# A change to a kernel

A Trainium2 kernel in raw Bass. Each change is traced through the code before it is run; then its result is given, and at the end why.

## The inputs

The reference program's inputs, by name, type and shape:

~~~text
L0_attn_x: float32 [8, 256, 128]
L0_attn_norm_w: float32 [128]
L0_attn_Wq: float32 [128, 128]
L0_attn_bq: float32 [128]
L0_attn_Wk: float32 [128, 128]
L0_attn_bk: float32 [128]
L0_attn_Wv: float32 [128, 128]
L0_attn_bv: float32 [128]
L0_attn_Wo: float32 [128, 128]
L0_attn_bo: float32 [128]
L0_ffn_w_gate: float32 [128, 8]
L0_ffn_b_gate: float32 [8]
L0_ffn_W1: float32 [8, 128, 512]
L0_ffn_b1: float32 [8, 512]
L0_ffn_W2: float32 [8, 512, 128]
L0_ffn_b2: float32 [8, 128]
~~~

## The kernel

This version passes the check below. Parts that the changes do not touch are left out, as marked.

~~~python
from contextlib import ExitStack
import numpy as np
import concourse.bass as bass
from concourse import mybir
F32 = mybir.dt.float32
BF16 = mybir.dt.bfloat16
I32 = mybir.dt.int32
U32 = mybir.dt.uint32
ALU = mybir.AluOpType
ACT = mybir.ActivationFunctionType
AX = mybir.AxisListType
P = 128
D = 128
B, T = 8, 256
NT = B * T // P
NQ = NT // 4
NE, HID = 8, 512
HC = HID // P
NS = NT + NE - 1
WCOLS = HID + HC + D
ECOLS = WCOLS + HC * D
SPL = 3
AHEAD = 5
NOTOK = NT * P
NH, HD = 16, 8
NPAIR = NH // 2
BLK = 6
JROWS = BLK * HD
SROWS = 2 * JROWS
MROW = SROWS
KROWS = MROW + 3
LN_EPS, RMS_EPS = 1e-5, 1e-6
NEG = -1e30
SCALE = 1.0 / float(np.sqrt(np.float32(HD)))
C_ID, C_UP, C_MS, C_ONE, C_J, C_REV, C_T = 0, 128, 256, 384, 512, 528, 536
C_MHALF = C_T + NS
C_PLACE = C_MHALF + 4
C_TOK = C_PLACE + P
C_LANE = C_TOK + NT
C_SELF = C_LANE + 1
C_END = C_SELF + NS
def constants():
# ... lines 43 to 49 left out
    c[:, C_REV:C_REV + NE] = NE - np.arange(NE)
    c[:, C_T:C_T + NS] = np.arange(NS)
    c[:, C_MHALF:C_MHALF + 4] = -0.5
    c[:, C_PLACE:C_PLACE + P] = i
# ... lines 54 to 57 left out
def build(nc, x_in, wqkvo, cols_in, rows_in, w_gate, experts_in, const_in, out):
    ctx = ExitStack()
    with ctx:
        def sb(name, shape, dt=F32):
            return ctx.enter_context(nc.sbuf_tensor(name, shape, dt))
        def sem(name):
            return ctx.enter_context(nc.semaphore(name))
        def sems(name, n):
            return [sem(f"{name}{i}") for i in range(n)]
        bank = [ctx.enter_context(nc.psum_tensor(f"bank{i}", [P, 512], F32)) for i in range(8)]
        x = sb("x", [P, NT, D])
        xn = sb("xn", [P, NT, D])
        cst = sb("cst", [P, C_END])
        cb = sb("cb", [P, C_J], BF16)
        wt = sb("wt", [P, 4, D])
        cols = sb("cols", [P, 3])
        rows = sb("rows", [P, 4 * D])
        experts = sb("experts", [P, NE, ECOLS])
        wg = sb("wg", [D, NE])
        ident = cst[:, C_ID:C_ID + P]
        ident_b = cb[:, C_ID:C_ID + P]
        norm_w, bv, bo = (rows[:, i * D:(i + 1) * D] for i in range(3))
        b_gate = rows[:, 3 * D:3 * D + NE]
        st6 = sb("st6", [P, NT, 6])
        mv = sb("mv", [P, NT, 2])
        vs = sb("vs", [P, NT])
        rs = sb("rs", [P, NT])
        gT = sb("gT", [P, 2, 512])
        lg = sb("lg", [P, NT, NE])
        sh = sb("sh", [P, NT, NE])
        ex = sb("ex", [P, NT, NE])
        mx = sb("mx", [P, NT])
        den = sb("den", [P, NT])
        pr = sb("pr", [P, NT])
        oh = sb("oh", [P, NT, NE])
        pick = sb("pick", [P, NT, NE])
        best = sb("best", [P, NT])
        onehot = sb("onehot", [P, NT, NE], BF16)
        before = sb("before", [P, NE, NT])
# ... lines 97 to 108 left out
        tilei = sb("tilei", [P, NT], I32)
        tilef = sb("tilef", [P, NT])
        lane = sb("lane", [P, NT])
        dlane = sb("dlane", [P, NT])
        dtile = sb("dtile", [P, NT])
        hot = sb("hot", [P, NT, NS])
        hot_tile = sb("hot_tile", [P, NT, 2, NS], BF16)
        hot_lane = sb("hot_lane", [P, NT, P], BF16)
        tokf = sb("tokf", [P, NS])
# ... lines 118 to 134 left out
        va = sb("va", [P, 2, 2, NH, 32])
        qz = [sb(f"qz{i}", [P, 2, 2, 4, T], BF16) for i in range(2)]
        ks = [sb(f"ks{i}", [P, NPAIR, T], BF16) for i in range(2)]
        mh = sb("mh", [P, 2, 2, 2, 4])
        mr = sb("mr", [P, 2, 2, 8])
# ... lines 140 to 147 left out
        xn_d = nc.dram_tensor("xn_d", [NOTOK + 1, D], F32, kind="Internal").ap()
        y_d = nc.dram_tensor("y_d", [NOTOK + NS * P, D], F32, kind="Internal").ap()
        sp_d = nc.dram_tensor("sp_d", [B * 2 * BLK * P, T], BF16, kind="Internal").ap()
# ... lines 151 to 154 left out
        zero_s = sem("zero_set")
        cb_s = sem("const_bf16")
        notok_s = sem("no_token_row_zeroed")
        static_s = sem("static_buffers_set")
        final_s = sems("out_written", NQ)
        ln_st = sems("ln_stats", 3)
        ln_mv = sems("ln_meanvar", 3)
        ln_vs = sems("ln_shifted_var", 3)
        ln_rs = sems("ln_scale", 3)
        ln_xn = sems("ln_normalised", 3)
        g_T = sems("gate_transposed", 2)
        g_Tc = sems("gate_transpose_copied", 2)
        g_lg = sems("gate_logits", 2)
        r_ch = sems("route_chain", 2)
        r_sh = sems("route_shifted", 2)
        r_ex = sems("route_exp", 2)
        r_oh = sems("route_onehot", 2)
        r_cnt = sems("route_counts", 2)
        r_te = sems("route_tile_experts", 2)
        r_hi = sems("route_hot_tile", 2)
        r_lo = sems("route_hot_lane", 2)
        r_inv = sems("route_inverse", 2)
        r_tok = sems("route_tokens", 2)
        xn_st = sems("xn_stored", 2)
        e_all = sem("experts_loaded")
        e_w = sems("expert_weights_copied", 2)
        e_xs = [sems(f"tile_gathered{f}_", 4) for f in range(2)]
        e_T = sems("sorted_transposed", 2)
        e_Tc = sems("sorted_transpose_copied", 2)
# ... lines 184 to 224 left out
        def need(eng, s, n):
            if not isinstance(n, int) or n > 0:
                eng.wait_ge(s, n)
        MM_BANK = dict(skip_group_check=True)
# ... lines 229 to 231 left out
        def _(sp):
            xv = x_in.rearrange("(t p) d -> p t d", p=P)
            for q in range(NQ):
                sp.dma_start(x[:, 4 * q:4 * q + 4, :], xv[:, 4 * q:4 * q + 4, :]).then_inc(x_in_s[q], 16)
                if q == 0:
                    sp.dma_start(cst[:, :], const_in).then_inc(cst_s, 16)
            sp.dma_start(wg[:, :], w_gate).then_inc(gate_s, 16)
            sp.dma_start(rows[:, :], rows_in.partition_broadcast(P)).then_inc(gate_s, 16)
            sp.dma_start(wt[:, :, :], wqkvo).then_inc(attw_s, 16)
            sp.dma_start(cols[:, :], cols_in).then_inc(attw_s, 16)
            for e in range(NE):
                sp.dma_start(experts[:, e, :], experts_in[e * P:(e + 1) * P, :]).then_inc(e_all, 16)
            sp.wait_ge(zero_s, 1)
            sp.dma_start(xn_d[NOTOK:NOTOK + 1, :], zero[0:1, :]).then_inc(notok_s, 16)
            def tok_view(dram, q):
                return dram[4 * q * P:4 * (q + 1) * P, :].rearrange("(t p) d -> p t d", p=P)
            def xn_stores(f):
                for q in range(NQ):
                    sp.wait_ge(ln_xn[2 * f], q + 1)
                    sp.dma_start(tok_view(xn_d, q), xn[:, 4 * q:4 * q + 4, :]).then_inc(xn_st[f], 16)
            def y_loads(f):
                for k in range(4):
                    sp.wait_ge(e_st[f][k], 16 * ((NS - k + 3) // 4))
                for q in range(NQ):
                    sp.dma_start(yg[:, 4 * q:4 * q + 4, :], tok_view(y_d, q)).then_inc(y_ld[f][q], 16)
            def split_stores(q):
                sp.wait_ge(q_spl, q + 1)
                for b in (2 * q, 2 * q + 1):
                    toks = slice(b % 2 * T, (b % 2 + 1) * T)
                    for t, first, last in ((0, spl[:, q % SPL, 0:1, 0, toks].broadcast_to((P, 3, T)),
                                            spl[:, q % SPL, 1:4, 0, toks]),
                                           (1, spl[:, q % SPL, 1:4, 1, toks], spl[:, q % SPL, 0:3, 1, toks])):
                        dst = sp_d[(2 * b + t) * t_rows:(2 * b + t + 1) * t_rows, :].rearrange(
                            "(c r) n -> r c n", c=BLK)
                        sp.dma_start(dst[:, 0:3, :], first).then_inc(q_std[q], 16)
                        sp.dma_start(dst[:, 3:6, :], last).then_inc(q_std[q], 16)
            def stack_load(b, k, half):
                r0 = b * (2 * t_rows) if isinstance(b, int) else sp.snap(b * (2 * t_rows))
                need(sp, a_st, 12 * (b - 2) + 6 * half + 6)
                for j in range(2):
                    rows_j = slice(JROWS * j, JROWS * (j + 1))
                    for t, buf in ((0, qz[k][rows_j, half, j, :, :]),
                                   (1, ks[k][rows_j, 4 * half:4 * half + 4, :])):
                        src = sp_d[bass.ds(r0 + t * t_rows, t_rows), :].rearrange("(c g r) n -> c g (r n)", c=BLK, g=4)
                        sp.dma_start(buf, src[:, 2 * half + j, :]).then_inc(a_stk[k][half], 16)
            def max_rows(b, k, half):
                sp.wait_ge(a_mtc, 2 * b + half + 1)
                sp.dma_start(qz[k][MROW:MROW + 3, half, :, :, :].rearrange("s j i n -> s (j i n)"), mT[:, half, :]
                             ).then_inc(a_m[half], 16)
            xn_stores(0)
            y_loads(0)
            sp.wait_ge(static_s, 8)
            split_stores(0)
            sp.wait_ge(q_std[0], 128)
            for b in range(2):
                for half in range(2):
                    stack_load(b, b, half)
                split_stores(b + 1)
            def step(b, bh, k, half, more):
                if half == 0:
                    max_rows(b, k, 1)
                elif more >= 1:
                    max_rows(b + 1, 1 - k, 0)
                if more >= 2:
                    stack_load(b + 2, k, half)
            max_rows(0, 0, 0)
            split_stores(NQ - 1)
            for q in range(1, NQ):
                sp.wait_ge(q_std[q], 128)
            for half in range(2):
                step(0, 0, 0, half, 2)
            with sp.Fori(0, 2) as i:
                for half in range(2):
                    step(2 * i + 1, i, 1, half, 2)
# ... lines 306 to 313 left out
            for q in range(NQ):
                sp.wait_ge(comb[1], q + 1)
                sp.dma_start(ov[:, 4 * q:4 * q + 4, :], x[:, 4 * q:4 * q + 4, :]).then_inc(final_s[q], 16)
            for q in range(NQ):
                sp.wait_ge(final_s[q], 16)
        @block.gpsimd
        def _(pool):
            pool.memset(zero[:, :], 0.0).then_inc(zero_s, 1)
            def ln_scale(n, q):
                tiles = slice(4 * q, 4 * q + 4)
                mul, add = (1.0 + RMS_EPS, RMS_EPS * LN_EPS) if n == 1 else (1.0, LN_EPS)
                pool.wait_ge(ln_mv[n], q + 1)
                pool.tensor_scalar(vs[:, tiles], mv[:, tiles, 1], mul, add, ALU.mult, ALU.add
                                   ).then_inc(ln_vs[n], 1)
                pool.wait_ge(ln_vs[n], q + 1)
                pool.tensor_tensor(rs[:, tiles], vs[:, tiles], cst[:, C_MHALF:C_MHALF + 4], ALU.pow
                                   ).then_inc(ln_rs[n], 1)
            def expert_tiles(f):
                def gather(t):
                    need(pool, e_T[f], t - 3)
                    pool.indirect_dma_start(xs_sb[:, t % 4, :], None, xn_d[:, :],
                                            bass.IndirectOffsetOnAxis(ap=tok_g[:, t:t + 1], axis=0)
                                            ).then_inc(e_xs[f][t % 4], 16)
                def scatter(t):
                    pool.wait_ge(e_yc[f], t + 1)
                    pool.indirect_dma_start(y_d[:, :], bass.IndirectOffsetOnAxis(ap=tok_s[:, t:t + 1], axis=0),
                                            ys_sb[:, t % 4, :], None).then_inc(e_st[f][t % 4], 16)
                pool.wait_ge(xn_st[f], 16 * NQ)
                if f == 0:
                    pool.wait_ge(notok_s, 16)
                pool.wait_ge(r_tok[f], 2)
                for t in range(AHEAD):
                    gather(t)
                for t in range(NS):
                    if t + AHEAD < NS:
                        gather(t + AHEAD)
                    scatter(t)
            pool.wait_ge(cst_s, 16)
            for q in range(NQ):
                ln_scale(0, q)
            for k in range(2):
                pool.memset(qz[k][:, :, :, :, :], 0.0).then_inc(static_s, 1)
                pool.memset(ks[k][:, :, :], 0.0).then_inc(static_s, 1)
            pool.memset(va[:, :, :, :, :], 0.0).then_inc(static_s, 1)
            pool.wait_ge(static_s, 5)
            for k in range(2):
                pool.memset(ks[k][96:128, :, :], -1.0).then_inc(static_s, 1)
                pool.wait_ge(static_s, 6 + k)
            pool.memset(va[:, :, :, :, HD:HD + 1], 1.0).then_inc(static_s, 1)
            expert_tiles(0)
            def residual(q):
                tiles = slice(4 * q, 4 * q + 4)
                bc = lambda row: row.unsqueeze(1).broadcast_to((P, 4, D))
                pool.wait_ge(ln_xn[1], q + 1)
                if q > 0:
                    pool.wait_ge(q_res, 3 * q)
                pool.tensor_tensor(res[:, :, :], xn[:, tiles, :], bc(norm_w), ALU.mult).then_inc(q_res, 1)
                pool.wait_ge(q_res, 3 * q + 1)
                pool.tensor_tensor(res[:, :, :], res[:, :, :], bc(bo), ALU.add).then_inc(q_res, 1)
                pool.wait_ge(q_res, 3 * q + 2)
                pool.tensor_tensor(x[:, tiles, :], x[:, tiles, :], res[:, :, :], ALU.add).then_inc(q_res, 1)
            ln_scale(1, 0)
            for q in range(1, NQ):
                ln_scale(1, q)
# ... lines 378 to 394 left out
            def mask(b, half, pp, late):
                pool.wait_ge(a_e, 12 * b + 6 * half + 3 * pp + 2 + late)
                n = 2 * pp + late
                need(pool, a_pm, 8 * b + 4 * half + n - 3)
                pool.tensor_tensor(turn[:, n:n + 1], zero[:, 0:1], zero[:, 0:1], ALU.add)
                if late:
                    p_ = pT[:, 3 * pp + 2, :].rearrange("p (h n) -> p h n", h=4)
                else:
                    p_ = pT[:, 3 * pp:3 * pp + 2, :].rearrange("p u (j n) -> p (u j) n", j=2)[:, :, 0:P]
                pool.affine_select(out=p_, in_=p_, pattern=[[0, 4], [1, P]], compare_op=ALU.is_ge, fill=0.0,
                                   base=0, channel_multiplier=-1).then_inc(a_pm, 1)
            def step(b, half, more=True):
                if half == 0:
                    max_split(b, 1)
                elif more:
                    max_split(b + 1, 0)
                for n in range(4):
                    mask(b, half, n // 2, n % 2)
                    if not more and half == 0 and n < NQ - 1:
                        ln_scale(2, n)
            max_split(0, 0)
            for half in range(2):
                step(0, half)
            with pool.Fori(0, 3) as i:
                for k in range(2):
                    for half in range(2):
                        step(2 * i + 1 + k, half)
            for half in range(2):
                step(7, half, more=False)
            ln_scale(2, NQ - 1)
            expert_tiles(1)
        @block.scalar
        def _(act):
            def gate_copy(f, q):
                act.wait_ge(g_T[f], q + 1)
                if q >= 2:
                    act.wait_ge(g_lg[f], q - 1)
                act.copy(gT[:, q % 2, :], bank[q % 2][:, :]).then_inc(g_Tc[f], 1)
            def route_exp(f):
                act.wait_ge(r_sh[f], 1)
                act.activation(ex[:, :, :], sh[:, :, :], ACT.Exp).then_inc(r_ex[f], 1)
            def expert_tiles(f):
                def copy_T(t, par):
                    act.wait_ge(e_T[f], t + 1)
                    need(act, e_h[f], t - 1)
                    act.copy(xsT[:, par, :], bank[par][:, 0:P]).then_inc(e_Tc[f], 1)
                def relu(t, par, k):
                    act.wait_ge(e_h[f], t + 1)
                    need(act, e_y[f], t - 1)
                    for c in range(2):
                        mm = act.activation(hT[:, par, c, :], bank[2 + 2 * par][:, c * P:(c + 1) * P], ACT.Relu,
                                            bias=ew[:, k, HID + c:HID + c + 1])
                    mm.then_inc(e_ha[f], 1)
                def step(t, k, do_T=True, do_h=True):
                    if do_T:
                        copy_T(t + 2, k % 2)
                    if do_h:
                        relu(t + 1, (k + 1) % 2, (k + 1) % 4)
                copy_T(0, 0)
                copy_T(1, 1)
                relu(0, 0, 0)
                for k in range(4):
                    step(k, k)
                with act.Fori(1, NS // 4) as i:
                    for k in range(4):
                        step(4 * i + k, k)
                for t in range(NS // 4 * 4, NS):
                    step(t, t % 4, do_T=t + 2 < NS, do_h=t + 1 < NS)
            for q in range(NQ):
                gate_copy(0, q)
            route_exp(0)
            expert_tiles(0)
            act.wait_ge(attw_s, 32)
            def quad_copy(q):
                act.wait_ge(q_T, q + 1)
                need(act, q_v, q - 1)
                act.copy(xnT[:, q % 2, :], bank[q % 2][:, :]).then_inc(q_Tc, 1)
            def quad_split1(q):
                act.wait_ge(q_qk, q + 1)
                if q >= SPL:
                    act.wait_ge(q_std[q - SPL], 128)
                for t in range(2):
                    mm = act.activation(spl[:, q % SPL, 0, t, :], bank[2 + 2 * (q % 2) + t][:, :], ACT.Identity,
                                        bias=cols[:, t:t + 1])
                mm.then_inc(q_s1, 1)
            def quad_split2(q):
                act.wait_ge(q_r, q + 1)
                act.copy(spl[:, q % SPL, 1, :, :], qkr[:, q % 2, :, :]).then_inc(q_s2, 1)
            for q in range(NQ):
                quad_copy(q)
                if q > 0:
                    quad_split2(q - 1)
                quad_split1(q)
            quad_split2(NQ - 1)
            def exp_unit(b, half, u):
                n = 12 * b + 6 * half + u
                act.wait_ge(a_st, n + 1)
                need(act, a_pv, 4 * (2 * b + half - 1) + (1, 1, 2, 3, 3, 4)[u]
                     if not isinstance(b, int) or 2 * b + half > 0 else 0)
                act.activation(pT[:, u, :], bank[2 + u % 2][:, :], ACT.Exp, scale=SCALE
                               ).then_inc(a_e, 1)
            def max_copy(b, half):
                act.wait_ge(a_mt, 2 * b + half + 1)
                need(act, a_m[half], 16 * b)
                act.copy(mT[:, half, :], bank[6][0:24, 0:P].bitcast(BF16)).then_inc(a_mtc, 1)
            def out_copy(b, half):
                act.wait_ge(a_pv, 4 * (2 * b + half) + 4)
                need(act, a_oT, 2 * b)
                act.copy(oT[half][:, :, :], bank[4 + half][:, :].rearrange("p (g n) -> p g n", g=2)
                         ).then_inc(a_ot, 1)
            def step(b, half, more, first=False):
                for u in range(6):
                    exp_unit(b, half, u)
                    if u == 2:
                        if half == 0:
                            max_copy(b, 1)
                        elif more:
                            max_copy(b + 1, 0)
                    if u == 3 and not (first and half == 0):
                        out_copy(b if half else b - 1, 1 - half)
                    if u == 3 and half == 1 and not first:
                        act.wait_ge(a_aT, b)
                        act.copy(anT[:, :], bank[7][:, 0:T]).then_inc(a_aTc, 1)
            max_copy(0, 0)
            for half in range(2):
                step(0, half, True, first=True)
            with act.Fori(0, 3) as i:
                for k in range(2):
                    for half in range(2):
                        step(2 * i + 1 + k, half, True)
            for half in range(2):
                step(7, half, False)
            out_copy(7, 1)
            gate_copy(1, 0)
            gate_copy(1, 1)
            act.wait_ge(a_aT, B)
            act.copy(anT[:, :], bank[7][:, 0:T]).then_inc(a_aTc, 1)
            gate_copy(1, 2)
            gate_copy(1, 3)
            route_exp(1)
            expert_tiles(1)
        @block.vector
        def _(dve):
            def ln_stats(n, q):
                if n == 0:
                    dve.wait_ge(x_in_s[q], 16)
                elif n == 1:
                    dve.wait_ge(comb[0], q + 1)
                for t in range(4 * q, 4 * q + 4):
                    i1 = dve.bn_stats(st6[:, t, :], x[:, t, :])
                i1.then_inc(ln_st[n], 1)
                dve.wait_ge(ln_st[n], q + 1)
                for t in range(4 * q, 4 * q + 4):
                    i1 = dve.bn_aggr(mv[:, t, :], st6[:, t, :])
                i1.then_inc(ln_mv[n], 1)
            def ln_apply(n, q):
                dve.wait_ge(ln_rs[n], q + 1)
                for t in range(4 * q, 4 * q + 4):
                    i1 = dve.tensor_scalar(xn[:, t, :], x[:, t, :], mv[:, t, 0:1], rs[:, t:t + 1],
                                           ALU.subtract, ALU.mult)
                i1.then_inc(ln_xn[n], 1)
            def layernorm(n):
                ln_stats(n, 0)
                for q in range(1, NQ):
                    ln_stats(n, q)
                    ln_apply(n, q - 1)
                ln_apply(n, NQ - 1)
            def route(f):
                for q in range(NQ):
                    dve.wait_ge(g_lg[f], q + 1)
                    i1 = dve.tensor_tensor(lg[:, 4 * q:4 * q + 4, :],
                                           bank[2 + q][:, 0:4 * NE].rearrange("p (t e) -> p t e", t=4),
                                           b_gate.unsqueeze(1).broadcast_to((P, 4, NE)), ALU.add)
                n = [0]
                def chain(ins):
                    n[0] += 1
                    ins.then_inc(r_ch[f], 1)
                    dve.wait_ge(r_ch[f], n[0])
                chain(i1)
                chain(dve.tensor_reduce(mx[:, :], lg[:, :, :], AX.X, ALU.max))
                mxb = mx[:, :].unsqueeze(2).broadcast_to((P, NT, NE))
                dve.tensor_tensor(sh[:, :, :], lg[:, :, :], mxb, ALU.subtract).then_inc(r_sh[f], 1)
                chain(dve.tensor_tensor(oh[:, :, :], lg[:, :, :], mxb, ALU.is_equal))
                chain(dve.tensor_tensor(pick[:, :, :], oh[:, :, :],
                                        cst[:, C_REV:C_REV + NE].unsqueeze(1).broadcast_to((P, NT, NE)), ALU.mult))
                chain(dve.tensor_reduce(best[:, :], pick[:, :, :], AX.X, ALU.max))
                dve.tensor_tensor(onehot[:, :, :], pick[:, :, :],
                                  best[:, :].unsqueeze(2).broadcast_to((P, NT, NE)), ALU.is_equal
                                  ).then_inc(r_oh[f], 1)
                dve.wait_ge(r_cnt[f], 1)
                inside = bank[6][:, 0:P].rearrange("p (t e) -> p t e", t=NT)
                total = bank[6][:, P:2 * P].rearrange("p (t e) -> p e t", t=NT)
                chain(dve.tensor_copy(before[:, :, 1:NT], total[:, :, 0:NT - 1]))
                chain(dve.tensor_tensor_scan(base[:, :, :].rearrange("p e t -> p (e t)"),
                                             keep[:, :, :].rearrange("p e t -> p (e t)"),
                                             before[:, :, :].rearrange("p e t -> p (e t)"),
                                             0.0, ALU.mult, ALU.add))
                chain(dve.tensor_tensor(cnt[:, :], base[:, :, NT - 1], total[:, :, NT - 1], ALU.add))
                chain(dve.tensor_tensor(gtj[:, :, :], cnt[:, :].unsqueeze(2).broadcast_to((P, NE, NT)),
                                        cst[:, C_J:C_J + NT].unsqueeze(1).broadcast_to((P, NE, NT)), ALU.is_gt))
                chain(dve.tensor_reduce(ntl[:, :], gtj[:, :, :], AX.X, ALU.add))
                chain(dve.tensor_tensor_scan(endt[:, :], ones8[:, :], ntl[:, :], 0.0, ALU.mult, ALU.add))
                chain(dve.tensor_tensor(begt[:, :], endt[:, :], ntl[:, :], ALU.subtract))
                chain(dve.scalar_tensor_tensor(slotb[:, :, :], begt[:, :].unsqueeze(2).broadcast_to((P, NE, NT)),
                                               float(P), base[:, :, :], ALU.mult, ALU.add))
                chain(dve.tensor_tensor(slotm[:, :, :], inside,
                                        slotb[:, :, :].rearrange("p e t -> p t e"), ALU.add))
                chain(dve.tensor_tensor(slotm[:, :, :], slotm[:, :, :], onehot[:, :, :], ALU.mult))
                chain(dve.tensor_reduce(slotf[:, :], slotm[:, :, :], AX.X, ALU.add))
                chain(dve.tensor_copy(sloti[:, :], slotf[:, :]))
                chain(dve.tensor_scalar(tilei[:, :], sloti[:, :], 7, None, ALU.logical_shift_right))
                chain(dve.tensor_copy(tilef[:, :], tilei[:, :]))
                chain(dve.scalar_tensor_tensor(lane[:, :], tilef[:, :], -float(P), slotf[:, :], ALU.mult, ALU.add))
                dve.tensor_tensor(dlane[:, :], cst[:, C_LANE:C_LANE + 1].broadcast_to((P, NT)), lane[:, :],
                                  ALU.subtract)
                dve.scalar_tensor_tensor(dtile[:, :], tilef[:, :], -float(P), cst[:, C_TOK:C_TOK + NT],
                                         ALU.mult, ALU.add)
                chain(dve.tensor_tensor(hot[:, :, :], tilef[:, :].unsqueeze(2).broadcast_to((P, NT, NS)),
                                        cst[:, C_T:C_T + NS].unsqueeze(1).broadcast_to((P, NT, NS)), ALU.is_equal))
                for part, d in enumerate((dlane, dtile)):
                    i1 = dve.tensor_tensor(hot_tile[:, :, part, :], hot[:, :, :],
                                           d[:, :].unsqueeze(2).broadcast_to((P, NT, NS)), ALU.mult)
                i1.then_inc(r_hi[f], 1)
                for q in range(NQ):
                    dve.tensor_tensor(hot_lane[:, 4 * q:4 * q + 4, :],
                                      lane[:, 4 * q:4 * q + 4].unsqueeze(2).broadcast_to((P, 4, P)),
                                      cst[:, C_PLACE:C_PLACE + P].unsqueeze(1).broadcast_to((P, 4, P)), ALU.is_equal
                                      ).then_inc(r_lo[f], 1)
                chain(dve.tensor_tensor(geq[:, :, :], cst[:, C_T:C_T + NS].unsqueeze(2).broadcast_to((P, NS, NE)),
                                        endt[:, :].unsqueeze(1).broadcast_to((P, NS, NE)), ALU.is_ge))
                chain(dve.tensor_reduce(tef[:, :], geq[:, :, :], AX.X, ALU.add))
                dve.tensor_scalar(te[:, :], tef[:, :], float(NE - 1), None, ALU.min).then_inc(r_te[f], 1)
                dve.wait_ge(r_ex[f], 1)
                chain(dve.tensor_reduce(den[:, :], ex[:, :, :], AX.X, ALU.add))
                chain(dve.reciprocal(mx[:, :], den[:, :]))
                chain(dve.tensor_scalar(pr[:, :], mx[:, :], 0.5, None, ALU.mult))
                dve.wait_ge(r_inv[f], 1)
                chain(dve.tensor_tensor(tokf[:, :], bank[7][:, 0:NS], cst[:, C_SELF:C_END], ALU.add))
                chain(dve.tensor_tensor(tokf[:, :], bank[7][:, NS:2 * NS], tokf[:, :], ALU.add))
                dve.tensor_scalar(tok_g[:, :], tokf[:, :], float(NOTOK), None, ALU.min).then_inc(r_tok[f], 1)
                dve.tensor_copy(tok_s[:, :], tokf[:, :]).then_inc(r_tok[f], 1)
            def expert_tiles(f):
                def relu(t, par, k):
                    dve.wait_ge(e_h[f], t + 1)
                    need(dve, e_y[f], t - 1)
                    for c in range(2, HC):
                        i1 = dve.tensor_scalar(hT[:, par, c, :], bank[3 + 2 * par][:, (c - 2) * P:(c - 1) * P],
                                               ew[:, k, HID + c:HID + c + 1], 0.0,
                                               ALU.add, ALU.max)
                    i1.then_inc(e_hd[f], 1)
                def weights(t, k):
                    e = dve.value_load(te[0:1, bass.ds(t, 1)], min_val=0, max_val=NE - 1)
                    need(dve, e_yc[f], t - 3)
                    dve.tensor_scalar(ew[:, k, :], experts[:, bass.ds(e, 1), 0:WCOLS].rearrange("p a c -> p (a c)"),
                                      1.0, None, ALU.mult).then_inc(e_w[f], 1)
                def out_copy(t, i, k):
                    dve.wait_ge(e_y[f], t + 1)
                    need(dve, e_st[f][k], 16 * i)
                    dve.tensor_tensor(ys_sb[:, k, :], bank[6 + k % 2][:, 0:D], ew[:, k, HID + HC:WCOLS], ALU.add
                                      ).then_inc(e_yc[f], 1)
                def step(t, i, k, do_w=True, do_h=True):
                    if do_h:
                        relu(t + 1, (k + 1) % 2, (k + 1) % 4)
                    out_copy(t, i, k)
                    if do_w:
                        weights(t + 3, (k + 3) % 4)
                dve.wait_ge(r_te[f], 1)
                dve.wait_ge(e_all, 16 * NE)
                weights(0, 0)
                weights(1, 1)
                weights(2, 2)
                relu(0, 0, 0)
                for k in range(4):
                    step(k, 0, k)
                with dve.Fori(1, NS // 4) as i:
                    for k in range(4):
                        step(4 * i + k, i, k)
                for t in range(NS // 4 * 4, NS):
                    step(t, NS // 4, t % 4, do_w=t + 3 < NS, do_h=t + 1 < NS)
            def combine(f, q):
                dve.wait_ge(y_ld[f][q], 16)
                for t in range(4 * q, 4 * q + 4):
                    i1 = dve.scalar_tensor_tensor(x[:, t, :], yg[:, t, :], pr[:, t:t + 1], x[:, t, :],
                                                  ALU.mult, ALU.add)
                i1.then_inc(comb[f], 1)
            dve.wait_ge(cst_s, 16)
            dve.tensor_copy(cb[:, :], cst[:, 0:C_J]).then_inc(cb_s, 1)
            dve.memset(keep[:, :, :], 1.0).then_inc(cb_s, 1)
            dve.memset(before[:, :, 0:1], 0.0)
# ... lines 684 to 688 left out
            dve.wait_ge(attw_s, 32)
            dve.tensor_scalar(wt[:, 0:3, :], wt[:, 0:3, :], cols[:, 2:3], None, ALU.mult).then_inc(w_nw, 1)
            route(0)
            expert_tiles(0)
            def quad_rest(q):
                par = q % 2
                dve.wait_ge(q_v, q + 1)
                dve.tensor_tensor(v[:, 4 * q:4 * q + 4, :], bank[6 + par][:, :].rearrange("p (t d) -> p t d", t=4),
                                  bv.unsqueeze(1).broadcast_to((P, 4, D)), ALU.add).then_inc(q_vc, 1)
                dve.wait_ge(q_s1, q + 1)
                need(dve, q_spl, q - 1)
                for t in range(2):
                    i1 = dve.scalar_tensor_tensor(qkr[:, par, t, :], bank[2 + 2 * par + t][:, :], cols[:, t:t + 1],
                                                  spl[:, q % SPL, 0, t, :], ALU.add, ALU.subtract)
                i1.then_inc(q_r, 1)
            def quad_split3(q):
                par = q % 2
                dve.wait_ge(q_s2, q + 1)
                dve.tensor_copy(spl[:, q % SPL, 2, 1, :], spl[:, q % SPL, 0, 1, :])
                dve.tensor_copy(spl[:, q % SPL, 2, 0, :], spl[:, q % SPL, 1, 0, :])
                dve.tensor_tensor(spl[:, q % SPL, 3, :, :], qkr[:, par, :, :], spl[:, q % SPL, 1, :, :],
                                  ALU.subtract).then_inc(q_spl, 1)
            for q in range(NQ + 2):
# ... lines 712 to 716 left out
                if q < NQ:
                    ln_apply(1, q)
                if 1 <= q <= NQ:
                    quad_rest(q - 1)
# ... lines 721 to 733 left out
            def v_spread(b, k):
                need(dve, a_pv, 8 * (b - 1))
                dve.tensor_scalar(va[:, k, :, :, 0:HD], v[:, bass.ds(2 * b, 2), :].rearrange(
                    "p t (h d) -> p t h d", h=NH), 1.0, None, ALU.mult).then_inc(a_va, 1)
            def normalise(b, qt):
                dve.wait_ge(a_oT, 2 * b + qt + 1)
                o = bank[7 - qt][:, :].rearrange("p (g j c) -> p g j c", g=NPAIR, j=2)
                dve.reciprocal(rl[:, qt, :, :], o[:, :, :, HD]).then_inc(a_rl, 1)
                dve.wait_ge(a_rl, 2 * b + qt + 1)
                dve.tensor_tensor(an[:, qt, :].rearrange("p (j g d) -> p g j d", j=2, g=NPAIR), o[:, :, :, 0:HD],
                                  rl[:, qt, :, :].unsqueeze(3).broadcast_to((P, NPAIR, 2, HD)), ALU.mult
                                  ).then_inc(a_an, 1)
            def add_out(b):
                dve.wait_ge(a_wo, b + 1)
                dve.tensor_tensor(x[:, bass.ds(2 * b, 2), :],
                                  bank[7][:, 0:2 * D].rearrange("p (t d) -> p t d", t=2),
                                  x[:, bass.ds(2 * b, 2), :], ALU.add).then_inc(a_x, 1)
            def step(b, k, half, more, first=False):
                for u in range(6):
                    if more:
                        max_unit(b + 1, half, u)
                    if more and half == 0 and u == 2:
                        v_spread(b + 1, 1 - k)
                    if not first:
                        if half == 0 and u == 5:
                            normalise(b - 1, 0)
                        if half == 1 and u == 0:
                            normalise(b - 1, 1)
                        if half == 1 and u == 5:
                            add_out(b - 1)
            dve.wait_ge(static_s, 8)
            dve.wait_ge(q_vc, NQ)
            v_spread(0, 0)
            for half in range(2):
                for u in range(6):
                    max_unit(0, half, u)
            for half in range(2):
                step(0, 0, half, True, first=True)
            dve.wait_ge(q_res, 3 * NQ)
            with dve.Fori(0, 3) as i:
# ... lines 774 to 778 left out
            ln_stats(2, 1)
            ln_apply(2, 0)
            normalise(6, 0)
            normalise(6, 1)
            ln_stats(2, 2)
            ln_apply(2, 1)
            add_out(6)
            ln_apply(2, 2)
            normalise(7, 0)
            normalise(7, 1)
            add_out(7)
            dve.wait_ge(a_x, B)
            ln_stats(2, 3)
            ln_apply(2, 3)
            route(1)
            expert_tiles(1)
            for q in range(NQ):
                combine(1, q)
        @block.tensor
        def _(pe):
            pe.wait_ge(cst_s, 16)
            def gate_turn(f, q):
                pe.wait_ge(ln_xn[2 * f], q + 1)
                if q >= 2:
                    pe.wait_ge(g_Tc[f], q - 1)
                for t in range(4):
                    mm = pe.transpose(bank[q % 2][:, t * P:(t + 1) * P], xn[:, 4 * q + t, :], ident)
                mm.then_inc(g_T[f], 1)
            def logits(f, q):
                pe.wait_ge(g_Tc[f], q + 1)
                for t in range(4):
                    mm = pe.matmul(bank[2 + q][:, t * NE:(t + 1) * NE], gT[:, q % 2, t * P:(t + 1) * P], wg[:, :],
                                   start=True, stop=True)
                mm.then_inc(g_lg[f], 1)
            def count_and_invert(f):
# ... lines 814 to 816 left out
                pe.matmul(bank[6][:, P:2 * P], cb[:, C_ONE:C_ONE + P], oh_, start=True, stop=True
                          ).then_inc(r_cnt[f], 1)
                pe.wait_ge(r_hi[f], 1)
                for t in range(NT):
                    if t % 4 == 0:
                        pe.wait_ge(r_lo[f], t // 4 + 1)
                    mm = pe.matmul(bank[7][:, 0:2 * NS], hot_lane[:, t, :],
                                   hot_tile[:, t, :, :].rearrange("p n s -> p (n s)"),
                                   start=(t == 0), stop=(t == NT - 1))
                mm.then_inc(r_inv[f], 1)
            def expert_tiles(f):
                def turn(t, i, k):
                    pe.wait_ge(e_xs[f][k], 16 * (i + 1))
                    need(pe, e_Tc[f], t - 1)
                    pe.transpose(bank[k % 2][:, 0:P], xs_sb[:, k, :], ident).then_inc(e_T[f], 1)
                def hidden(t, i, k):
                    pe.wait_ge(e_Tc[f], t + 1)
                    pe.wait_ge(e_w[f], t + 1)
                    need(pe, e_ha[f], t - 1)
                    need(pe, e_hd[f], t - 1)
                    for c in range(HC):
                        mm = pe.matmul(bank[2 + 2 * (k % 2) + c // 2][:, (c % 2) * P:(c % 2 + 1) * P],
                                       ew[:, k, c * P:(c + 1) * P], xsT[:, k % 2, :], start=True, stop=True)
                    mm.then_inc(e_h[f], 1)
                def output(t, k):
                    e = pe.value_load(te[0:1, bass.ds(t, 1)], min_val=0, max_val=NE - 1)
                    pe.wait_ge(e_ha[f], t + 1)
                    pe.wait_ge(e_hd[f], t + 1)
                    need(pe, e_yc[f], t - 1)
                    for c in range(HC):
                        mm = pe.matmul(bank[6 + k % 2][:, 0:D], hT[:, k % 2, c, :],
                                       experts[:, bass.ds(e, 1), WCOLS + c * D:WCOLS + (c + 1) * D].rearrange("p a c -> p (a c)"), start=(c == 0), stop=(c == HC - 1))
                    mm.then_inc(e_y[f], 1)
                def step(t, i, k, do_T=True, do_h=True):
                    if do_T:
                        turn(t + 2, i + (k + 2) // 4, (k + 2) % 4)
                    if do_h:
                        hidden(t + 1, i + (k + 1) // 4, (k + 1) % 4)
                    output(t, k)
                turn(0, 0, 0)
                turn(1, 0, 1)
                hidden(0, 0, 0)
                for k in range(4):
                    step(k, 0, k)
                with pe.Fori(1, NS // 4) as i:
                    for k in range(4):
                        step(4 * i + k, i, k)
                for t in range(NS // 4 * 4, NS):
                    step(t, NS // 4, t % 4, do_T=t + 2 < NS, do_h=t + 1 < NS)
# ... lines 866 to 868 left out
            for q in range(NQ):
                if q + 1 < NQ:
                    gate_turn(0, q + 1)
                logits(0, q)
            count_and_invert(0)
            expert_tiles(0)
            pe.wait_ge(w_nw, 1)
            def quad_turn(q):
                pe.wait_ge(ln_xn[1], q + 1)
                need(pe, q_Tc, q - 1)
                for t in range(4):
                    mm = pe.transpose(bank[q % 2][:, t * P:(t + 1) * P], xn[:, 4 * q + t, :], ident)
                mm.then_inc(q_T, 1)
            def quad_qk(q):
                pe.wait_ge(q_Tc, q + 1)
                need(pe, q_r, q - 1)
                for t in range(2):
                    mm = pe.matmul(bank[2 + 2 * (q % 2) + t][:, :], wt[:, t, :], xnT[:, q % 2, :],
                                   start=True, stop=True)
                mm.then_inc(q_qk, 1)
            def quad_v(q):
                need(pe, q_vc, q - 1)
                for t in range(4):
                    mm = pe.matmul(bank[6 + q % 2][:, t * D:(t + 1) * D], xnT[:, q % 2, t * P:(t + 1) * P],
                                   wt[:, 2, :], start=True, stop=True)
                mm.then_inc(q_v, 1)
# ... lines 895 to 903 left out
            def scores_q(b, bh, k, half, u):
# ... lines 905 to 909 left out
                if w < 2:
                    pair = 4 * half + 2 * pp + w
                    ov = o[:, :].rearrange("p (j n) -> p j n", j=2)
                    pe.matmul(ov[:, :, P:T], ident_b, maskS.unsqueeze(1).broadcast_to((P, 2, P)),
                              start=True, stop=False, **MM_BANK)
                    for j in range(2):
                        mm = pe.matmul(ov[:, j, :], qz[k][0:SROWS, half, j, pair - 4 * half, P:T], ks[k][0:SROWS, pair, :],
                                       start=False, stop=True, **MM_BANK)
                else:
                    ov = o[:, :].rearrange("p (h n) -> p h n", h=4)
                    pe.matmul(ov, ident_b, maskS.unsqueeze(1).broadcast_to((P, 4, P)),
                              start=True, stop=False, **MM_BANK)
                    for h in range(4):
                        pair = 4 * half + 2 * pp + h // 2
                        mm = pe.matmul(ov[:, h, :], qz[k][0:SROWS, half, h % 2, pair - 4 * half, 0:P], ks[k][0:SROWS, pair, 0:P],
                                       start=False, stop=True, **MM_BANK)
                mm.then_inc(a_s, 1)
            def scores_k(b, k, half, u):
# ... lines 928 to 932 left out
                if w < 2:
                    pair = 4 * half + 2 * pp + w
                    ov = o[:, :].rearrange("p (j n) -> p j n", j=2)
                    mm = pe.matmul(ov, ks[k][0:KROWS, pair, 0:P], qz[k][0:KROWS, half, :, pair - 4 * half, :],
                                   start=True, stop=True, **MM_BANK)
                else:
                    ov = o[:, :].rearrange("p (i j n) -> p i j n", i=2, j=2)
                    for i in range(2):
                        pair = 4 * half + 2 * pp + i
                        mm = pe.matmul(ov[:, i, :, :], ks[k][0:KROWS, pair, P:T], qz[k][0:KROWS, half, :, pair - 4 * half, P:T],
                                       start=True, stop=True, **MM_BANK)
                mm.then_inc(a_st, 1)
# ... lines 945 to 960 left out
            def turn_max(b, half):
                pe.wait_ge(a_mb, 2 * b + half + 1)
                o = bank[6][0:24, 0:P].bitcast(BF16)
                for qt in range(2):
                    mm = pe.transpose(o[:, qt * P:(qt + 1) * P],
                                      mb[:, half, qt, :, :].rearrange("p s h -> p (s h)"), ident_b)
                mm.then_inc(a_mt, 1)
            def turn_out(b, qt):
                pe.wait_ge(a_ot, 2 * b + 2)
                for g in range(4):
                    mm = pe.transpose(bank[7 - qt][:, g * P:(g + 1) * P], oT[g // 2][:, g % 2, qt * P:(qt + 1) * P],
                                      ident)
                mm.then_inc(a_oT, 1)
            def turn_norm(b):
                pe.wait_ge(a_an, 2 * b + 2)
                for qt in range(2):
                    mm = pe.transpose(bank[7][:, qt * P:(qt + 1) * P], an[:, qt, :], ident)
                mm.then_inc(a_aT, 1)
            def project(b):
                pe.wait_ge(a_aTc, b + 1)
                for qt in range(2):
                    mm = pe.matmul(bank[7][:, qt * D:(qt + 1) * D], anT[:, qt * P:(qt + 1) * P], wt[:, 3, :],
                                   start=True, stop=True)
                mm.then_inc(a_wo, 1)
            def step(b, bh, k, half, more, first=False):
                for u in range(6):
                    scores_k(b, k, half, u)
                    if more:
                        scores_q(b + 1, bh, 1 - k, half, u)
                    if u < 2 and half:
                        pv(b, k, 0, 1, u)
                    elif u < 2 and not first:
                        pv(b - 1, 1 - k, 1, 1, u)
                    if u == 2:
                        if half == 0:
                            if not first:
                                pe.wait_ge(a_mtc, 2 * b + 1)
                            turn_max(b, 1)
                        elif more:
                            if not first:
                                pe.wait_ge(a_an, 2 * b)
                            pe.wait_ge(a_mtc, 2 * b + 2)
                            turn_max(b + 1, 0)
                    if u == 3 or u == 4:
                        pv(b, k, half, 0, u - 3)
                    if half == 0 and not first:
                        if u == 4:
                            need(pe, a_x, b - 1)
                            turn_out(b - 1, 0)
                        if u == 5:
                            pe.wait_ge(a_mtc, 2 * b + 2)
                            turn_out(b - 1, 1)
                    if half == 1 and not first:
                        if u == 2:
                            turn_norm(b - 1)
                        if u == 4:
                            project(b - 1)
# ... lines 1018 to 1052 left out
_INS = ["x", "wqkvo", "cols", "rows", "w_gate", "experts", "const"]
def kernel(L0_attn_x, L0_attn_norm_w, L0_attn_Wq, L0_attn_bq, L0_attn_Wk, L0_attn_bk, L0_attn_Wv, L0_attn_bv,
# ... lines 1055 to 1075 left out
    args = [nc.dram_tensor(n, a.shape, mybir.dt.from_np(a.dtype), kind="ExternalInput").ap()
            for n, a in arrays.items()]
    out = nc.dram_tensor("out_0", (B * T, D), F32, kind="ExternalOutput").ap()
# ... lines 1079 to 1082 left out
~~~

## The check

Each version is built for the chip and then run in the instruction-level simulator with its race detector on. The run must end, and the outputs must be finite and agree with the reference within bounds. A version can fail by a data race, a semaphore race, a deadlock, NaN or inf, wrong values, a read of memory that it has not written, or a refusal by the build. The simulator fills memory that was never written with NaN and refuses most reads of bytes that still belong to an earlier tile.

## Change 1, to the kernel above

~~~diff
--- before.py
+++ after.py
@@ -81,6 +81,7 @@
         st6 = sb("st6", [P, NT, 6])
         mv = sb("mv", [P, NT, 2])
         vs = sb("vs", [P, NT])
+        nb = sb("nb", [P, NT])
         rs = sb("rs", [P, NT])
         gT = sb("gT", [P, 2, 512])
         lg = sb("lg", [P, NT, NE])
@@ -161,6 +162,8 @@
         ln_mv = sems("ln_meanvar", 3)
         ln_vs = sems("ln_shifted_var", 3)
         ln_rs = sems("ln_scale", 3)
+        ln_nb = sems("ln_bias", 3)
+        ln_xa = sems("ln_normalised_act", 3)
         ln_xn = sems("ln_normalised", 3)
         g_T = sems("gate_transposed", 2)
         g_Tc = sems("gate_transpose_copied", 2)
@@ -171,6 +174,7 @@
         r_oh = sems("route_onehot", 2)
         r_cnt = sems("route_counts", 2)
         r_te = sems("route_tile_experts", 2)
+        r_hot = sems("route_tile_equal", 2)
         r_hi = sems("route_hot_tile", 2)
         r_lo = sems("route_hot_lane", 2)
         r_inv = sems("route_inverse", 2)
@@ -248,6 +252,7 @@
             def xn_stores(f):
                 for q in range(NQ):
                     sp.wait_ge(ln_xn[2 * f], q + 1)
+                    sp.wait_ge(ln_xa[2 * f], q + 1)
                     sp.dma_start(tok_view(xn_d, q), xn[:, 4 * q:4 * q + 4, :]).then_inc(xn_st[f], 16)
             def y_loads(f):
                 for k in range(4):
@@ -280,7 +285,7 @@
                              ).then_inc(a_m[half], 16)
             xn_stores(0)
             y_loads(0)
-            sp.wait_ge(static_s, 8)
+            sp.wait_ge(static_s, 6)
             split_stores(0)
             sp.wait_ge(q_std[0], 128)
             for b in range(2):
@@ -328,6 +333,12 @@
                 pool.wait_ge(ln_vs[n], q + 1)
                 pool.tensor_tensor(rs[:, tiles], vs[:, tiles], cst[:, C_MHALF:C_MHALF + 4], ALU.pow
                                    ).then_inc(ln_rs[n], 1)
+            def hot_tiles(f):
+                pool.wait_ge(r_hot[f], 1)
+                for part, d in enumerate((dlane, dtile)):
+                    i1 = pool.tensor_tensor(hot_tile[:, :, part, :], hot[:, :, :],
+                                            d[:, :].unsqueeze(2).broadcast_to((P, NT, NS)), ALU.mult)
+                i1.then_inc(r_hi[f], 1)
             def expert_tiles(f):
                 def gather(t):
                     need(pool, e_T[f], t - 3)
@@ -352,19 +363,19 @@
             for q in range(NQ):
                 ln_scale(0, q)
             for k in range(2):
-                pool.memset(qz[k][:, :, :, :, :], 0.0).then_inc(static_s, 1)
-                pool.memset(ks[k][:, :, :], 0.0).then_inc(static_s, 1)
+                pool.memset(qz[k][:, :, :, :, :].rearrange("p h j i n -> p (h j i n)").bitcast(F32), 0.0
+                            ).then_inc(static_s, 1)
+                pool.memset(ks[k][:, :, :], -1.0).then_inc(static_s, 1)
             pool.memset(va[:, :, :, :, :], 0.0).then_inc(static_s, 1)
             pool.wait_ge(static_s, 5)
-            for k in range(2):
-                pool.memset(ks[k][96:128, :, :], -1.0).then_inc(static_s, 1)
-                pool.wait_ge(static_s, 6 + k)
             pool.memset(va[:, :, :, :, HD:HD + 1], 1.0).then_inc(static_s, 1)
+            hot_tiles(0)
             expert_tiles(0)
             def residual(q):
                 tiles = slice(4 * q, 4 * q + 4)
                 bc = lambda row: row.unsqueeze(1).broadcast_to((P, 4, D))
                 pool.wait_ge(ln_xn[1], q + 1)
+                pool.wait_ge(ln_xa[1], q + 1)
                 if q > 0:
                     pool.wait_ge(q_res, 3 * q)
                 pool.tensor_tensor(res[:, :, :], xn[:, tiles, :], bc(norm_w), ALU.mult).then_inc(q_res, 1)
@@ -422,9 +433,16 @@
             for half in range(2):
                 step(7, half, more=False)
             ln_scale(2, NQ - 1)
+            hot_tiles(1)
             expert_tiles(1)
         @block.scalar
         def _(act):
+            def ln_apply(n, q):
+                act.wait_ge(ln_nb[n], q + 1)
+                for t in range(4 * q + 2, 4 * q + 4):
+                    i1 = act.activation(xn[:, t, :], x[:, t, :], ACT.Identity, bias=nb[:, t:t + 1],
+                                        scale=rs[:, t:t + 1])
+                i1.then_inc(ln_xa[n], 1)
             def gate_copy(f, q):
                 act.wait_ge(g_T[f], q + 1)
                 if q >= 2:
@@ -461,7 +479,10 @@
                 for t in range(NS // 4 * 4, NS):
                     step(t, t % 4, do_T=t + 2 < NS, do_h=t + 1 < NS)
             for q in range(NQ):
-                gate_copy(0, q)
+                ln_apply(0, q)
+                if q > 0:
+                    gate_copy(0, q - 1)
+            gate_copy(0, NQ - 1)
             route_exp(0)
             expert_tiles(0)
             act.wait_ge(attw_s, 32)
@@ -481,6 +502,7 @@
                 act.wait_ge(q_r, q + 1)
                 act.copy(spl[:, q % SPL, 1, :, :], qkr[:, q % 2, :, :]).then_inc(q_s2, 1)
             for q in range(NQ):
+                ln_apply(1, q)
                 quad_copy(q)
                 if q > 0:
                     quad_split2(q - 1)
@@ -522,14 +544,17 @@
                 for k in range(2):
                     for half in range(2):
                         step(2 * i + 1 + k, half, True)
-            for half in range(2):
-                step(7, half, False)
+            step(7, 0, False)
+            for q in range(NQ - 1):
+                ln_apply(2, q)
+            step(7, 1, False)
             out_copy(7, 1)
             gate_copy(1, 0)
             gate_copy(1, 1)
             act.wait_ge(a_aT, B)
             act.copy(anT[:, :], bank[7][:, 0:T]).then_inc(a_aTc, 1)
             gate_copy(1, 2)
+            ln_apply(2, 3)
             gate_copy(1, 3)
             route_exp(1)
             expert_tiles(1)
@@ -549,7 +574,9 @@
                 i1.then_inc(ln_mv[n], 1)
             def ln_apply(n, q):
                 dve.wait_ge(ln_rs[n], q + 1)
-                for t in range(4 * q, 4 * q + 4):
+                dve.scalar_tensor_tensor(nb[:, 4 * q:4 * q + 4], mv[:, 4 * q:4 * q + 4, 0], -1.0,
+                                         rs[:, 4 * q:4 * q + 4], ALU.mult, ALU.mult).then_inc(ln_nb[n], 1)
+                for t in range(4 * q, 4 * q + 2):
                     i1 = dve.tensor_scalar(xn[:, t, :], x[:, t, :], mv[:, t, 0:1], rs[:, t:t + 1],
                                            ALU.subtract, ALU.mult)
                 i1.then_inc(ln_xn[n], 1)
@@ -609,12 +636,9 @@
                                   ALU.subtract)
                 dve.scalar_tensor_tensor(dtile[:, :], tilef[:, :], -float(P), cst[:, C_TOK:C_TOK + NT],
                                          ALU.mult, ALU.add)
-                chain(dve.tensor_tensor(hot[:, :, :], tilef[:, :].unsqueeze(2).broadcast_to((P, NT, NS)),
-                                        cst[:, C_T:C_T + NS].unsqueeze(1).broadcast_to((P, NT, NS)), ALU.is_equal))
-                for part, d in enumerate((dlane, dtile)):
-                    i1 = dve.tensor_tensor(hot_tile[:, :, part, :], hot[:, :, :],
-                                           d[:, :].unsqueeze(2).broadcast_to((P, NT, NS)), ALU.mult)
-                i1.then_inc(r_hi[f], 1)
+                dve.tensor_tensor(hot[:, :, :], tilef[:, :].unsqueeze(2).broadcast_to((P, NT, NS)),
+                                        cst[:, C_T:C_T + NS].unsqueeze(1).broadcast_to((P, NT, NS)), ALU.is_equal
+                                  ).then_inc(r_hot[f], 1)
                 for q in range(NQ):
                     dve.tensor_tensor(hot_lane[:, 4 * q:4 * q + 4, :],
                                       lane[:, 4 * q:4 * q + 4].unsqueeze(2).broadcast_to((P, 4, P)),
@@ -761,7 +785,7 @@
                             normalise(b - 1, 1)
                         if half == 1 and u == 5:
                             add_out(b - 1)
-            dve.wait_ge(static_s, 8)
+            dve.wait_ge(static_s, 6)
             dve.wait_ge(q_vc, NQ)
             v_spread(0, 0)
             for half in range(2):
@@ -799,6 +823,7 @@
             pe.wait_ge(cst_s, 16)
             def gate_turn(f, q):
                 pe.wait_ge(ln_xn[2 * f], q + 1)
+                pe.wait_ge(ln_xa[2 * f], q + 1)
                 if q >= 2:
                     pe.wait_ge(g_Tc[f], q - 1)
                 for t in range(4):
@@ -875,6 +900,7 @@
             pe.wait_ge(w_nw, 1)
             def quad_turn(q):
                 pe.wait_ge(ln_xn[1], q + 1)
+                pe.wait_ge(ln_xa[1], q + 1)
                 need(pe, q_Tc, q - 1)
                 for t in range(4):
                     mm = pe.transpose(bank[q % 2][:, t * P:(t + 1) * P], xn[:, 4 * q + t, :], ident)
~~~

### Trace

1. The diff, hunk by hunk.
 - `nb`, [P, NT] F32, is new (64 bytes a partition).
 - `ln_nb`, `ln_xa` (3 each) and `r_hot` (2) are new semaphores.
 - SP: `xn_stores` also waits `ln_xa[2 * f]`; the `static_s` wait goes from 8 to 6.
 - Pool: `hot_tiles(f)` writes `hot_tile` and increments `r_hi`. `qz` is cleared through an F32 view, `ks` is filled with -1.0 whole, and the two memsets of rows 96:128 and their waits go. `residual` also waits `ln_xa[1]`. `hot_tiles` precedes each `expert_tiles`.
 - ACT: a new `ln_apply(n, q)` handles tiles 4q+2 and 4q+3. It is placed before the gate copies, before `quad_copy(q)`, between `step(7, 0, False)` and `step(7, 1, False)`, and before `gate_copy(1, 3)`.
 - DVE: `ln_apply` writes `nb`, then only tiles 4q and 4q+1. `hot` increments `r_hot`, and its chain wait and the two multiplies go. The `static_s` wait becomes 6.
 - PE: `gate_turn` and `quad_turn` also wait `ln_xa`.

2. Static buffers: can a wait for 6 be met too early? The increments are qz0, ks0, qz1, ks1 and va, which make 5. `pool.wait_ge(static_s, 5)` then holds the sixth, the 1.0 column of `va`, until all five have finished. So 6 means everything is set. The `qz` view has 2·2·4·256 = 4096 bf16, which is 2048 F32 and even; zero has the same bytes in both types.

3. Do -1.0 values in `ks` rows 0:96 reach a matmul? JROWS = 48, and `stack_load` writes rows 0:48 and 48:96 for pairs `4 * half:4 * half + 4`, both halves. That covers rows 0:96 of all 8 pairs. Rows 96:99, which `scores_k` reads through KROWS, keep -1.0 as before. SP passes static 6 before any load, so the loads land after the fill.

4. ACT arithmetic and first reads. `nb` = (mean · -1) · rs, and ACTIVATE gives func(scale·x + bias) = rs·x - mean·rs, the value DVE computes. ACT waits `ln_nb[n]` only. DVE waited `ln_rs[n]` before writing `nb`, so `rs` is ordered transitively. For n = 0 the `x` load was waited for in `ln_stats`. The [P,1] bias and scale are legal on ACT by the Trainium skill's ScalarE page.

5. Who overwrites what ACT reads? `residual(q)` writes `x` after `ln_xa[1]` reaches q+1. `combine` follows `y_ld`, then the scatters and gathers, then `xn_st`, which SP issues after `ln_xa[2 * f]`. `xn` of phase 1 is read by PE and Pool, and both wait `ln_xa[1]`. Phase 2 rewrites it after DVE's `dve.wait_ge(q_res, 3 * NQ)`, which ACT inherits through `ln_nb[2]`. `nb` and `rs` of one phase are rewritten only after that phase's consumers have run.

6. Moved `hot_tile`. Pool waits `r_hot[f]`, carried by the `hot` instruction, which DVE issues after `dlane` and `dtile`. The PSUM page describes the VectorE queue as strict FIFO, and the increment fires on completion. PE still waits `r_hi[f]` ≥ 1, now incremented on Pool's second multiply. All operands are in SBUF, so GpSimd may take them. The removed chain wait guarded DVE readers of `hot`; none remain. `geq` reads `endt`, waited for by its own chain earlier.

7. Phase 0 order: does ACT block PE? PE runs `gate_turn(0, q + 1)` before `logits(0, q)`. ACT runs apply 0, apply 1, gate_copy 0, apply 2, gate_copy 1. `gate_turn(0, 1)` needs `ln_xa[0]` ≥ 2, and nothing before apply 1 on ACT waits for PE. `gate_copy(0, 2)` needs `g_lg` ≥ 1 from `logits(0, 0)`, which follows `gate_turn(0, 1)`: satisfied. `gate_turn(0, 3)` needs apply 3, which waits at most behind `gate_copy(0, 1)`. The order closes.

8. Phase 1 order. ACT runs `ln_apply(1, q)`, `quad_copy(q)`, `quad_split2(q - 1)`, `quad_split1(q)`. DVE runs `ln_apply(1, q)` before `quad_rest(q - 1)`, so `nb` for q does not need `quad_split1(q - 1)` through the printed lines. The PE loop that calls `quad_turn`, `quad_qk` and `quad_v` is left out, so whether a turn runs ahead of `quad_qk` stays open.

9. Phase 2: can ACT's `ln_apply(2, q)` for q = 0, 1, 2 finish before `step(7, 1, False)` starts? Each needs `act.wait_ge(ln_nb[2], q + 1)`. DVE's printed tail is `ln_stats(2, 1)`, `ln_apply(2, 0)`, `normalise(6, 0)`, `normalise(6, 1)`, `ln_stats(2, 2)`, `ln_apply(2, 1)`, `add_out(6)`, `ln_apply(2, 2)`. For q = 0 no PE wait stands between. For q = 1 the normalises need `a_oT` 13 and 14, from `turn_out(6, ·)` in PE's step 7, half 0. Those need `a_ot` ≥ 14, and ACT's `out_copy(6, 1)` at u = 3 of step 7, half 0, is the 14th. That is available.

10. For q = 2, `ln_nb[2]` reaches 3 only after `add_out(6)`. It begins `dve.wait_ge(a_wo, b + 1)`, that is `a_wo` ≥ 7. `project(b - 1)` increments `a_wo` once at half 1, u = 4, for b = 1..7. The seventh is `project(6)` in PE's step 7, half 1.

11. `project(6)` begins `pe.wait_ge(a_aTc, b + 1)`, that is `a_aTc` ≥ 7. On ACT the increments come from `if u == 3 and half == 1 and not first`: none for b = 0, one each for b = 1..6 in the `Fori`, giving 6. The seventh is in `step(7, 1, False)` at u = 3, and the eighth is after `out_copy(7, 1)`.

12. The changed ACT order places `for q in range(NQ - 1): ln_apply(2, q)`, q = 2 included, ahead of `step(7, 1, False)`. The cycle is ACT `ln_apply(2, 2)` on `ln_nb[2]` ≥ 3; DVE `add_out(6)` on `a_wo` ≥ 7; PE `project(6)` on `a_aTc` ≥ 7; the copy behind ACT's blocked wait. Is there another source of `a_aTc`? The only printed increments are the two `copy(anT...)` lines, both later on ACT. Could DVE pass `add_out(6)` otherwise? Its queue is in order and `ln_apply(2, 2)` is printed after it. In the old order ACT had no such wait, so `step(7, 1)` ran freely and the chain resolved.

13. The tail `ln_apply(2, 3)` sits after the last `anT` copy, so `add_out(7)` and `a_x` = B can be reached before it. That placement carries no cycle, but it is never reached.

14. Weighing. The static fill, the split normalisation, its guards and the Pool multiplies close on printed waits. The phase 1 PE order is unseen, and a fault there would be a hang too. The phase 2 cycle holds on every schedule, with exact counts 3, 7 and 7. The forecast is a hang in the last attention block, before the second routing.

Verdict before the run: it deadlocks (chance of passing: 3 in 100).

### Result

The version deadlocked.

~~~text
DeadlockException: Deadlock detected!
simulate(): machine quiescent with 29 timeline(s) still parked — deadlock:
  core 0 I-1662: parked on SemWait { wait: SyncWait { sync_type: semaphore, id: 129, ant_name: Some("ln_bias2"), wait_mode: sem_ge_imm, wait_value: Some(3), wait_reg: None }, receive_overhead_ns: 8 }
  core 0 I-2645: parked on SemWait { wait: SyncWait { sync_type: semaphore, id: 247, ant_name: Some("attn_projected"), wait_mode: sem_ge_imm, wait_value: Some(7), wait_reg: None }, receive_overhead_ns: 7 }
[cut]
~~~

## Trying a fix

Steps 10 to 12 already found the cycle: `ln_bias2` ≥ 3 is ACT's `ln_apply(2, 2)`, and `attn_projected` ≥ 7 is likely DVE's `add_out(6)`. The message is cut before the other parked waits. A repair can issue the seventh `anT` copy before that third apply.

~~~diff
--- before.py
+++ after.py
@@ -546,8 +546,9 @@
                         step(2 * i + 1 + k, half, True)
             step(7, 0, False)
-            for q in range(NQ - 1):
+            for q in range(NQ - 2):
                 ln_apply(2, q)
             step(7, 1, False)
             out_copy(7, 1)
+            ln_apply(2, 2)
             gate_copy(1, 0)
             gate_copy(1, 1)
~~~

`step(7, 1, False)` now supplies `a_aTc` 7, so `project(6)`, `add_out(6)` and `ln_nb[2]` 3 can follow. ACT reached the wait for 3, so applies 0 and 1 may stay early. Counts and space are unchanged. The left-out PE tail is the risk: `gate_copy(1, 2)` needs `logits(1, 0)`, and `ln_apply(2, 3)` stands behind it. A `gate_turn(1, 3)` ahead of those logits would hang. Passing is likely. Chance of passing: 83 in 100.

The patched version passed the check.

The run bears out the cause: with the third apply behind `out_copy(7, 1)`, the kernel ends and its outputs pass; it was not run on a chip. The patch cures the fault and keeps the whole split. It gives up the early place of one apply, where the wait for `ln_nb[2]` ≥ 3 could not be met. The forecast's risk in the left-out PE tail did not arise. No other printed place needs the same mend.

## Why change 1 failed

A wait may stand in an engine's in-order stream only if no link in the chain that raises its count needs something which that engine issues later. The rule comes from the in-order queues and the exact counts. Before the change DVE alone applied the phase 2 normalisation, so ACT had no such wait ahead of its seventh `anT` copy. The cycle lies in the program's semaphore counts, so a chip would hang too (not run); the Trainium skill's page on debugging hangs lists an unsatisfiable set of semaphore waits as a usual cause.

The trace in hindsight. The forecast was right, and steps 10 to 12 decided it; their counts hold. Step 9 holds as well, so the third trip alone closes the cycle. Step 4's two values are equal in exact arithmetic only, since ACT and DVE round at different places; the patched version's run shows that the bounds allow the difference. Step 8 left the order of the left-out PE loop open; reaching the phase 2 wait shows that phase 1 did not hang in the simulator. Step 13 called its tail order free of a cycle without sight of the left-out PE tail; the patched version's run settles in the simulator that this order completes.

To carry over. When a wait is added in the middle of one engine's stream, follow the awaited increment back through the other engines' queues, with counts for each trip, and check that none of them needs an increment which the first engine issues after the new wait.
